# A change to a kernel

A Trainium2 kernel in raw Bass. Each change is traced through the code before it is run; then its result is given, and at the end why.

## The inputs

The reference program's inputs, by name, type and shape:

~~~text
x: float32 [16, 512, 128]
adj: float32 [16, 512, 512]
L0_gnn_eps: float32 [1]
L0_gnn_W1: float32 [128, 256]
L0_gnn_b1: float32 [256]
L0_gnn_W2: float32 [256, 128]
L0_gnn_b2: float32 [128]
L1_gnn_w_se: float32 [3, 128]
L1_gnn_b_se: float32 [3]
L1_gnn_conv1_w: float32 [128, 128, 1]
L1_gnn_bn1_g: float32 [128]
L1_gnn_bn1_b: float32 [128]
L1_gnn_bn1_m: float32 [128]
L1_gnn_bn1_v: float32 [128]
L1_gnn_conv2_w: float32 [128, 128, 17]
L1_gnn_bn2_g: float32 [128]
L1_gnn_bn2_b: float32 [128]
L1_gnn_bn2_m: float32 [128]
L1_gnn_bn2_v: float32 [128]
L1_gnn_w_msg: float32 [128, 128]
L1_gnn_b_msg: float32 [128]
L1_gnn_w_ih: float32 [384, 256]
L1_gnn_b_ih: float32 [384]
L1_gnn_w_hh: float32 [384, 128]
L1_gnn_b_hh: float32 [384]
L2_gnn_W: float32 [128, 128]
L2_gnn_a1: float32 [128]
L2_gnn_a2: float32 [128]
L2_gnn_g1: float32 [512]
L2_gnn_b1: float32 [512]
L2_gnn_g2: float32 [512]
L2_gnn_b2: float32 [512]
L2_gnn_g3: float32 [128]
L2_gnn_b3: float32 [128]
L3_gnn_W_w: float32 [128, 128]
L3_gnn_W_b: float32 [128]
L3_gnn_a_w: float32 [256]
L3_gnn_a_b: float32 [1]
~~~

## The kernel

This version passes the check below. Parts that the changes do not touch are left out, as marked.

~~~python
from contextlib import ExitStack
import numpy as np
import concourse.bass as bass
from concourse import mybir
P = 128
ALU = mybir.AluOpType
ACT = mybir.ActivationFunctionType
AX = mybir.AxisListType
F32 = mybir.dt.float32
F32R = mybir.dt.float32r
I32 = mybir.dt.int32
LN_EPS = 1e-5
# ... lines 13 to 17 left out
COLS = ["b1_0", "b1_1", "bn1_v", "bn2_v", "bn1_g", "bn2_g", "bn1_m", "bn2_m", "bn1_b", "bn2_b",
# ... lines 19 to 21 left out
CI = {n: i for i, n in enumerate(COLS)}
ROWS = ["b2", "b_msg", "W_b"]
RI = {n: i for i, n in enumerate(ROWS)}
class Steps:
    def __init__(self, eng, sem, b, per_batch):
        self.eng, self.sem, self.base, self.per, self.k = eng, sem, b * per_batch, per_batch, 0
    def did(self, ins):
        ins.then_inc(self.sem, 1)
        self.k += 1
    def wait(self):
        self.eng.wait_ge(self.sem, self.base + self.k)
# ... lines 33 to 43 left out
        st.did(eng.scalar_tensor_tensor(out=tmp, in0=y, scalar=-0.5, in1=y, op0=ALU.mult, op1=ALU.mult))
# ... lines 45 to 47 left out
        st.did(eng.scalar_tensor_tensor(out=y, in0=tmp, scalar=1.5, in1=y, op0=ALU.add, op1=ALU.mult))
# ... lines 49 to 61 left out
def norm_shift(pool, st, t, zero):
    st.wait()
    st.did(pool.tensor_tensor(t.a[:, :], t.mv[:, :, 0], t.y[:, :], ALU.mult))
    st.wait()
    st.did(pool.tensor_tensor(t.h[:, :], zero[:, :], t.a[:, :], ALU.subtract))
    st.end()
def norm_apply(eng, sem, dst, src, t):
    for c in range(4):
        eng.tensor_scalar(dst[:, c, :], src[:, c, :], t.mv[:, c, 0:1], t.y[:, c:c + 1],
                          ALU.subtract, ALU.mult).then_inc(sem, 1)
def build(nc, x_tok, x_fm, adj_t, w1, w2, cols, rows, scal, b_se, w_se, conv1, conv2, w_msg, w_ih, w_hh,
          l2_w, l2_wt, l3_w, l3_wt, ident_in, out):
    B, N, D = x_tok.shape
    C = N // P
    TAPS = conv2.shape[1]
    PAD = TAPS // 2
    BN = B * N
    PAIRS = TAPS // 2
    M = N // 2
    L = M + PAD
    with ExitStack() as ctx:
        def sb(name, shape, dt=F32):
            return ctx.enter_context(nc.sbuf_tensor(name, shape, dt))
        def sem(name):
            return ctx.enter_context(nc.semaphore(name))
# ... lines 87 to 90 left out
        def psum(name, shape):
            return ctx.enter_context(nc.psum_tensor(name, shape, F32))
        low = [psum(f"bank{i}", [P, 512]) for i in range(5)]
        wide = psum("wide", [P, 2, 512])
        bank = [*low, wide[:, 0, :], wide[:, 1, :], psum("bank7", [P, 512])]
        def tok(t):
            return t[:, :].rearrange("p (c d) -> p c d", c=C)
        def pair(name, shape):
            return tmp.enter_context(nc.sbuf_tensor(name + "_hi", shape, F32R)), \
                tmp.enter_context(nc.sbuf_tensor(name + "_lo", shape, F32R))
        with ExitStack() as tmp:
            w1p = pair("w1", [P, 2 * D])
            conv1p = pair("conv1", [P, D])
            conv2p = pair("conv2", [P, TAPS + PAIRS, D])
            wihp = pair("wih", [P, 2, 3 * D])
            whhp = pair("whh", [P, 3 * D])
# ... lines 107 to 114 stand in the diff
        adj = sb("adj", [P, B, C, N])
        with ExitStack() as tmp:
            h0p = pair("h0", [P, N])
            x1p = [pair(f"x1_{i}", [P, N]) for i in range(2)]
            c1p = pair("c1", [P, 3, L])
            xcp = pair("xc", [P, N])
            xnp_ = pair("xn", [P, N])
        zT = sb("zT", [P, C, N])
# ... lines 123 to 129 stand in the diff
        t1 = sb("t1", [P, C, B])
        tt1 = sb("tt1", [P, B, C])
        tt1k = sb("tt1k", [P, 2, B, C])
        st3 = sb("st3", [P, B, 6])
        e1 = sb("e1", [P, 2, B * C])
        ejT = sb("ejT", [P, C, B])
        xk = sb("xk", [P, C, D])
        xT = sb("xT", [P, N])
        col = sb("col", [P, len(COLS)])
# ... lines 139 to 144 left out
        ident = sb("ident", [P, P])
        ones = sb("ones", [P, P])
# ... lines 147 to 159 left out
        F_ = sb("F_", [P, (C - 1) * 48 + P], F32R)
# ... lines 161 to 165 left out
        yk = sb("yk", [P, C, D])
# ... lines 167 to 169 left out
        msg = sb("msg", [P, C, D])
        AT = sb("AT", [P, C, N])
        trT = sb("trT", [P, N])
        tzT = sb("tzT", [P, N])
        ghT = sb("ghT", [P, N])
        nT = sb("nT", [P, N])
# ... lines 176 to 196 left out
        nm2 = sb("nm2", [P, 1])
        esum = sb("esum", [P, 1])
        c0 = sb("c0", [P, 1])
        mj = sb("mj", [P, C])
# ... lines 201 to 207 stand in the diff
        mv3 = sb("mv3", [P, 2])
        a3 = sb("a3", [P, 2])
        nmax = sb("nmax", [P, C])
# ... lines 211 to 218 left out
        xcT = trT
        vT = ghT
        LT = AT
        hpT = nT
# ... lines 223 to 226 left out
        s_chunk = [sem(f"s_chunk{c}") for c in range(C)]
        s_adj = sem("s_adj")
        s_ah = sem("s_ah")
# ... lines 230 to 235 stand in the diff
        s_x = sem("s_x")
        s_xf = sem("s_xf")
        s_pre = sem("s_pre")
# ... lines 239 to 285 left out
        s_whk = sem("s_whk")
        s_ec = sem("s_ec")
        s_x2st = sem("s_x2st")
        s_whst = sem("s_whst")
        DIST = [1, 6, 7, 2]
# ... lines 291 to 297 stand in the diff
        EB = [4, 2]
        PA = [yk[:].rearrange("p c d -> p (c d)"), x2k[:].rearrange("p c d -> p (c d)"), x1T[:, 0, :], x1T[:, 1, :]]
        block = ctx.enter_context(nc.Block())
# ... lines 301 to 305 left out
        def iterations(eng, iteration):
            iteration(0, 0, True, False)
            with eng.Fori(0, (B - 2) // 2) as i:
# ... lines 309 to 312 left out
        s_ETc = sem("s_ETc")
        s_eist = sem("s_eist")
        s_mbp = sem("s_mbp")
        s_ps = sem("s_ps")
        s_c0 = sem("s_c0")
# ... lines 318 to 326 stand in the diff
        s_ebcC = sem("s_ebcC")
        s_whl = sem("s_whl")
        s_lC = sem("s_lC")
# ... lines 330 to 347 left out
        s_l3m = sem("s_l3m")
# ... lines 349 to 370 left out
        s_mv4 = sem("s_mv4")
        s_v4 = sem("s_v4")
        s_rt4 = sem("s_rt4")
# ... lines 374 to 379 stand in the diff
        x2f = [flat3(xk), ghT[:, :]]
        posi = [flat3(msg), Sx[:, :]]
        expo = [x2T, ebc[0][:, :]]
        y3T = [AT[:, i, :] for i in (0, 1)]
        gB = [tok(AT[:, i, :]) for i in (2, 3)]
        numT = [zT[:, i, :] for i in (0, 1)]
        y4 = [tok(zT[:, i, :]) for i in (2, 3)]
        hw = tok(PTs[0])
        outk = [outk_[:, :, :], tok(PTs[3])]
        Y3 = [0, 1, 2, 4]
        def carve(tile, sizes):
            at, out_ = 0, []
            for n in sizes:
                out_.append(tile[:, at:at + n])
                at += n
# ... lines 395 to 412 left out
        def raw(at, n):
            first = at < 12 * D
            slot = B - 3 if first else B - 2
            at = at if first else at - 12 * D
# ... lines 417 to 434 left out
        def _(sp):
# ... lines 436 to 441 left out
            for c in range(C):
                sp.dma_start(adj[:, adj_slot(0), c, :], adj_t[0, c * P:(c + 1) * P, :]).then_inc(s_chunk[c], 16)
            sp.dma_start(xT[:], x_fm[0]).then_inc(s_xf, 16)
            for dst, src in ((l2w[:], l2_w), (l3w[:], l3_w),
# ... lines 446 to 450 left out
                sp.dma_start(dst, src).then_inc(s_w, 16)
            sp.dma_start(raw(12 * D, TAPS * D).rearrange("p (k d) -> p k d", d=D), conv2).then_inc(s_w2, 16)
            for dst, src in ((raw(2 * D, D), conv1), (raw(3 * D, 3 * D), w_hh),
                             (raw(6 * D, 6 * D).rearrange("p (q g) -> p q g", q=2),
                              w_ih.rearrange("(q p) g -> p q g", p=P))):
                sp.dma_start(dst, src).then_inc(s_w3, 16)
# ... lines 457 to 460 left out
            def store_wh(b):
                sp.wait_ge(s_whk, 2 * (b + 1))
# ... lines 463 to 477 left out
            sp.wait_ge(s_ETc, 1)
# ... lines 479 to 481 left out
            def load_ebc(b, p, s):
                sp.dma_start(ebc[p][:], ei_dram[b].broadcast_to((P, N))).then_inc(s, 16)
            load_ebc(0, 0, s_ebcC)
            sp.dma_start(whk[:].rearrange("p c d -> p (c d)"), wh_dram[0]).then_inc(s_whl, 16)
# ... lines 486 to 494 stand in the diff
                load_ebc(b, p, s_ebcC)
            load_ebc_again(2, 0)
            def third(t, p, more):
                if more > 1:
                    load_ebc_again(t + 3, 1 - p)
                if more > 0:
                    sp.wait_ge(s_hp, t + 1)
                    sp.dma_start(whk[:].rearrange("p c d -> p (c d)"), wh_dram[t + 1]).then_inc(s_whl, 16)
                sp.wait_ge(s_hpe, t + 1)
                sp.dma_start(hp_dram[t], hpT[:]).then_inc(s_hpst, 16)
            with sp.Fori(0, (B - 4) // 2) as i:
                third(i * 2, 0, 2)
                third(i * 2 + 1, 1, 2)
# ... lines 508 to 537 left out
        def _(pool):
# ... lines 539 to 545 left out
            def x1_low(b, p):
                pool.wait_ge(s_x1T, 2 * (b + 1))
                pool.tensor_tensor(x1p[p][1][:], x1T[:, p, :], x1p[p][0][:].bitcast(F32),
                                   ALU.subtract).then_inc(s_x1l, 1)
            def c1_low(b):
                pool.wait_ge(s_c1T, 4 * b + 1)
                even, odd, later = c1_phases()
                pool.tensor_tensor(c1d[:, 0, 0:L], even, odd, ALU.subtract).then_inc(s_c1l, 1)
                pool.tensor_tensor(c1d[:, 1, 0:L - 1], later, odd[:, 0:L - 1], ALU.subtract).then_inc(s_c1l, 1)
                for k, (whole, n) in enumerate(((c1d[:, 0, :], L), (c1d[:, 1, :], L - 1), (odd, L))):
                    pool.wait_ge(s_c1T, 4 * b + k + 2)
                    pool.tensor_tensor(c1p[1][:, k, 0:n], whole[:, 0:n], c1p[0][:, k, 0:n].bitcast(F32),
                                       ALU.subtract).then_inc(s_c1l, 1)
            def AT_low(b):
                for c in range(C):
                    pool.wait_ge(s_ah, C * b + c + 1)
                    pool.tensor_tensor(ATp[1][:, c, :], AT[:, c, :], ATp[0][:, c, :].bitcast(F32),
                                       ALU.subtract).then_inc(s_al, 1)
# ... lines 564 to 580 left out
            x1_low(0, 0)
            iterations(pool, iteration)
            root(2, B - 1, nb)
            pool.wait_ge(s_nmp, B)
# ... lines 585 to 590 stand in the diff
            root_of_variance(C, s_ps, VAR1)
            def leaky_sum(t, i, c):
                pool.wait_ge(s_lC, LB * t + 2 * (i + 1))
                pool.tensor_tensor(LT[:, c, :], LT[:, c, :], LR[:, c - 2, :], ALU.add).then_inc(s_aC, 1)
            def score(t, i, c):
# ... lines 596 to 601 left out
                pool.tensor_scalar(zT[:, c, :], LT[:, c, :], c2[:, c:c + 1], d2[:, c:c + 1],
                                   ALU.mult, ALU.add).then_inc(s_z, 1)
            leaky_sum(0, 0, 2)
            root_of_variance(C, s_on, VAR2)
# ... lines 606 to 622 left out
            def norm_4(b):
# ... lines 624 to 630 left out
                pool.tensor_tensor(nb4[:, b, :], zero4[:, :], a4[:, b, :], ALU.subtract).then_inc(s_rt4, 1)
# ... lines 632 to 646 left out
        def _(act):
# ... lines 648 to 653 left out
            def hidden(b):
                for h in range(2):
# ... lines 656 to 658 left out
                    act.activation(hidT[:, h, :], bank[3 + h][:], ACT.Relu,
                                   bias=col[:, CI["b1_0"] + h:CI["b1_0"] + h + 1]).then_inc(s_hidr, 1)
# ... lines 661 to 672 left out
            def iteration(t, p, first, last):
# ... lines 674 to 676 left out
                act.activation(c1w[:, PAD:PAD + N], bank[2][:], ACT.Relu, bias=bnbi[:, 0:1],
                               scale=bnsc[:, 0:1]).then_inc(s_c1T, 1)
# ... lines 679 to 706 left out
                act.activation(xcp[0][:], xcT[:], ACT.Relu, bias=bnbi[:, 1:2]).then_inc(s_xc, 1)
                act.activation(xcT[:], xcT[:], ACT.Relu, bias=bnbi[:, 1:2]).then_inc(s_xc, 1)
                act.wait_ge(s_nmp, t + 1)
                act.copy(xnp_[0][:], bank[2][:]).then_inc(s_xn, 1)
# ... lines 711 to 716 left out
                act.activation(ghT[:], bank[7][:], ACT.Identity,
                               bias=col[:, CI["b_hh_n"]:CI["b_hh_n"] + 1]).then_inc(s_gh, 1)
                act.wait_ge(s_gate, GATES * t + 2)
                act.wait_ge(s_xcl, t + 1)
                act.activation(trT[:], bank[4][:], ACT.Tanh, bias=half_b[:, 0:1], scale=0.5).then_inc(s_tr, 1)
                act.wait_ge(s_gate, GATES * t + 3)
                act.activation(tzT[:], bank[5][:], ACT.Tanh, bias=half_b[:, 1:2], scale=0.5).then_inc(s_tz, 1)
                act.wait_ge(s_gru, GRU_STEPS * t + 2)
                act.activation(nT[:], nT[:], ACT.Tanh,
                               bias=col[:, CI["b_ih_n"]:CI["b_ih_n"] + 1]).then_inc(s_n, 1)
# ... lines 727 to 734 left out
            act.copy(ET[:], bank[2][0:B * C, 0:P]).then_inc(s_ETc, 1)
            act.wait_ge(s_l3p, 2)
            act.copy(l3m[:, 0:D], bank[3][:, 0:D]).then_inc(s_l3m, 1)
            act.copy(l3m[:, D:], ident[:, P - 1:P]).then_inc(s_l3m, 1)
            for k in range(2):
                act.activation(v34c[:, k:k + 1], bank[6][:, k:k + 1], ACT.Identity, bias=v34[:, k:k + 1],
                               scale=-1.0 / D).then_inc(s_l3m, 1)
            def normed(b, p, c, s):
                act.activation(LT[:, c, :], ebc[p][:], ACT.Identity, bias=tt1[:, b, c:c + 1],
                               scale=s1[:, c:c + 1]).then_inc(s, 1)
            act.wait_ge(s_ps, STAT1)
            def leaky_parts(b, p, c, relu, s):
# ... lines 747 to 763 stand in the diff
                    if isinstance(b, int) and b == 1 and i > 1:
                        act.wait_ge(s_zd, i - 1)
                    elif isinstance(b, int) and b == 1:
# ... lines 767 to 773 left out
            def keep_shares(t, first):
# ... lines 775 to 777 left out
                act.copy(shares[:], bank[6][:]).then_inc(s_rc, 1)
            def third(t, p, first, second, last):
                for c in range(C):
                    act.wait_ge(s_mx, C * t + c + 1)
                    if not first:
                        act.wait_ge(s_pt, C * t)
                    act.activation(PTs[c][:], bank[c][:], ACT.Exp, bias=nmax[:, c:c + 1],
                                   accum_out=rsum[:, c:c + 1]).then_inc(s_ex, 1)
                if not first:
# ... lines 787 to 793 stand in the diff
            third(0, 0, True, False, False)
            third(1, 1, False, True, False)
            with act.Fori(0, (B - 4) // 2) as i:
                third(i * 2 + 2, 0, False, False, False)
                third(i * 2 + 3, 1, False, False, False)
            third(B - 2, 0, False, False, True)
            third(B - 1, 1, False, False, True)
            keep_shares(B - 1, False)
            act.wait_ge(s_st3, STAT3)
            def positive(b):
# ... lines 804 to 806 left out
                act.activation(posi[b % 2], hT[b % 2], ACT.Relu, bias=a3[:, 1:2], scale=a3[:, 0:1]).then_inc(s_elu, 1)
            def negative(b):
                act.activation(expo[b % 2], hT[b % 2], ACT.Exp, bias=a3[:, 1:2], scale=a3[:, 0:1]).then_inc(s_elu, 1)
            def head_e(b):
# ... lines 811 to 813 left out
                act.activation(eE[:, b, :], q3[:, b, 0, :], ACT.Exp, bias=ec[:, 0:1]).then_inc(s_efx, 1)
                act.activation(gB[b % 2][:, :, D - 1], q3[:, b, 1, :], ACT.Exp, bias=ec[:, 1:2]).then_inc(s_efx, 1)
            def weigh(b):
                act.wait_ge(s_rf, 2 * (b + 1))
                for c in range(C):
                    act.activation(gB[b % 2][:, c, 0:D - 1], bank[Y3[b % 4]][:, c * D:(c + 1) * D - 1], ACT.Identity,
                                   bias=nb3[:, b, c:c + 1], scale=rF[:, b, c:c + 1]).then_inc(s_g, 1)
            def keep_num(b):
# ... lines 822 to 824 left out
                act.copy(numT[b % 2], bank[3][:]).then_inc(s_numc, 1)
            def divide(b):
# ... lines 827 to 829 left out
                for c in range(C):
                    act.activation(hw[:, c, :], weighed(c)[:, 0:D], ACT.Copy, scale=fw[:, b, 2, c:c + 1]).then_inc(s_hw, 1)
# ... lines 832 to 846 left out
        def _(dve):
# ... lines 848 to 947 left out
            def iteration(t, p, first, last):
# ... lines 949 to 975 left out
                for c0_, c1, src in msg_psum():
                    ins = dve.tensor_tensor(msg[:, c0_:c1], src[:, :, 0:D], row[:, RI["b_msg"]:RI["b_msg"] + 1, :]
# ... lines 978 to 1071 left out
            st.wait()
            st.did(dve.tensor_tensor(e1[:, 1, :], e1[:, 0, :], e1[:, 0, :], ALU.mult))
            st.did(dve.tensor_reduce(mj[:], ejT[:], AX.X, ALU.add))
            st.wait()
            st.did(dve.tensor_scalar(mj[:], mj[:], 1.0 / B, None, ALU.mult))
            st.wait()
# ... lines 1078 to 1083 left out
            st.wait()
# ... lines 1085 to 1087 left out
            st.wait()
            st.did(dve.tensor_tensor(djq[:], djq[:], dj[:], ALU.mult))
            st.did(dve.tensor_tensor(nm2[:], mtot[:], mtot[:], ALU.mult))
            st.wait()
            st.did(dve.tensor_reduce(vj[:], djq[:], AX.X, ALU.add))
            st.did(dve.scalar_tensor_tensor(out=vare[:], in0=vare[:], scalar=1.0 / BN, in1=nm2[:], op0=ALU.mult,
                                            op1=ALU.subtract))
            st.wait()
            st.did(dve.tensor_scalar(vj[:], vj[:], 1.0 / B, vare[:, 0:1], ALU.mult, ALU.add))
            st.wait()
            st.did(dve.tensor_scalar(lv[:], vj[:], LN_EPS, None, ALU.add))
            assert st.k == VAR1
            st.did(dve.tensor_scalar(t1[:], dj[:], mtot[:, 0:1], None, ALU.subtract))
            keep_wh(B - 1)
            dve.wait_ge(s_pw, 1)
            st.did(dve.tensor_tensor(s1[:], lr[:], col[:, CI["g1_0"]:CI["g1_0"] + C], ALU.mult))
            st.wait()
            st.did(dve.tensor_tensor(t1[:], t1[:], s1[:].rearrange("p (c a) -> p c a", a=1).broadcast_to((P, C, B)),
                                     ALU.mult))
            st.wait()
            st.did(dve.tensor_tensor(tt1[:], t1[:].rearrange("p c b -> p b c"),
# ... lines 1109 to 1115 stand in the diff
            dve.tensor_tensor(vu[:], s1[:], s1[:], ALU.mult).then_inc(s_lk, 1)
            dve.wait_ge(s_lk, 5)
# ... lines 1118 to 1136 stand in the diff
            s2.did(dve.scalar_tensor_tensor(out=vl[:], in0=mv2[:, :, 1], scalar=1 - SLOPE * SLOPE, in1=vl[:],
                                            op0=ALU.mult, op1=ALU.add))
            s2.wait()
            s2.did(dve.scalar_tensor_tensor(out=mn[:], in0=mn[:], scalar=2 * SLOPE * (1 - SLOPE), in1=mv2[:, :, 0],
                                            op0=ALU.mult, op1=ALU.mult))
            s2.did(dve.tensor_scalar(ml[:], mv2[:, :, 0], 1 - SLOPE, None, ALU.mult))
            s2.wait()
            s2.did(dve.tensor_tensor(lv[:], vl[:], mn[:], ALU.add))
            assert s2.k == VAR2
            dve.scalar_tensor_tensor(out=ml[:], in0=be1, scalar=SLOPE, in1=ml[:], op0=ALU.mult,
                                     op1=ALU.add).then_inc(s_ml, 1)
            dve.wait_ge(s_pw, 2)
            s2.did(dve.tensor_tensor(c2[:], lr[:], col[:, CI["g2_0"]:CI["g2_0"] + C], ALU.mult))
            s2.wait()
            dve.wait_ge(s_ml, 1)
            s2.did(dve.tensor_tensor(d2[:], c2[:], ml[:], ALU.mult))
            s2.wait()
            dve.tensor_tensor(d2[:], col[:, CI["be2_0"]:CI["be2_0"] + C], d2[:], ALU.subtract).then_inc(s_st2, 1)
# ... lines 1155 to 1161 left out
            def row_max(t, c, first):
# ... lines 1163 to 1165 left out
                dve.tensor_reduce(nmax[:, c:c + 1], bank[c][:], AX.X, ALU.max, negate=True).then_inc(s_mx, 1)
            def row_shares(t, first):
# ... lines 1168 to 1170 left out
                dve.reciprocal(rrec[:], rsum[:]).then_inc(s_rr, 1)
# ... lines 1172 to 1178 left out
            def masked(t, c):
                dve.wait_ge(s_pt, C * t + c + 1)
                dve.tensor_tensor(PA[c], bank[PB[c]][:], adj[:, t, c, :], ALU.mult).then_inc(s_pa, 1)
            def third_stats(t):
                dve.wait_ge(s_hpe, t + 1)
                dve.bn_stats(st3[:, t, :], hpT[:]).then_inc(s_hps, 1)
            def third(t, first, second, last):
                for c in range(C):
                    row_max(t, c, first)
                if not first and not second:
                    third_stats(t - 2)
                if not last:
                    for c in range(2):
                        third_leaky(t + 1, c)
                row_shares(t, first)
                masked(t, 0)
                if not first:
# ... lines 1196 to 1202 stand in the diff
                dve.wait_ge(s_st2, 1)
                dve.tensor_scalar(zT[:, c, :], LT[:, c, :], c2[:, c:c + 1], d2[:, c:c + 1],
# ... lines 1205 to 1211 stand in the diff
            product_out(B - 1, False)
            third_stats(B - 1)
            s3 = Steps(dve, s_st3, 0, STAT3)
            dve.wait_ge(s_hps, B)
            s3.did(dve.bn_aggr(mv3[:], st3[:, :, :].rearrange("p b s -> p (b s)")))
            s3.wait()
            s3.did(dve.tensor_scalar(lv[:, 0:1], mv3[:, 1:2], LN_EPS, None, ALU.add))
            dve.wait_ge(s_pw, 3)
            s3.did(dve.tensor_tensor(a3[:, 0:1], lr[:, 0:1], col[:, CI["g3"]:CI["g3"] + 1], ALU.mult))
            s3.wait()
            s3.did(dve.tensor_tensor(lt[:, 0:1], a3[:, 0:1], mv3[:, 0:1], ALU.mult))
            s3.wait()
            s3.did(dve.tensor_tensor(a3[:, 1:2], col[:, CI["b3"]:CI["b3"] + 1], lt[:, 0:1], ALU.subtract))
# ... lines 1225 to 1232 left out
            def stats_3(b):
                dve.wait_ge(s_y3t, b + 1)
                for c in range(C):
                    dve.bn_stats(bn3[:, b % 2, c, :], tok(bank[Y3[b % 4]])[:, c, :]).then_inc(s_bs3, 1)
                for c in range(C):
                    dve.wait_ge(s_bs3, C * b + c + 1)
                    dve.bn_aggr(mv3k[:, b, c, :], bn3[:, b % 2, c, :]).then_inc(s_mv3, 1)
# ... lines 1240 to 1254 left out
            def weights(b):
                dve.wait_ge(s_wd, b + 1)
                whole = wide[:, :, 0:2 * (D + 1)].rearrange("p g (c k) -> p g c k", k=D + 1)[:, :, :, D]
# ... lines 1258 to 1303 left out
        def _(pe):
            def mm(out_, w, x, start, stop):
                return pe.matmul(out_, w, x, start=start, stop=stop)
# ... lines 1307 to 1310 left out
            def turn4(dst, src):
                for c in range(C):
                    ins = pe.transpose(dst[:, c * P:(c + 1) * P], src[:, c * P:(c + 1) * P], ident[:])
                return ins
            def flat(t):
                return t[:].rearrange("p c d -> p (c d)")
            def keep_awake(dst, n):
                for _ in range(n):
                    mm(dst[:, P:2 * P], ones[:], ones[:], True, True)
            def aggregate(b):
# ... lines 1321 to 1324 left out
                for c in range(C):
                    if alone:
                        pe.wait_ge(s_chunk[c], 16)
                    ins = mm(bank[4][:], xk[:, c, :], adj[:, adj_slot(b), c, :], c == 0, c == C - 1)
# ... lines 1329 to 1358 left out
            def third_in(b):
# ... lines 1360 to 1364 left out
                for c in range(C):
                    ins = mm(wh_psum(c), vT[:, c * P:(c + 1) * P], l2wt[:], True, True)
                ins.then_inc(s_wh, 1)
            def iteration(t, p, first, last):
# ... lines 1369 to 1371 left out
                for c0_, c1, dst in msg_psum():
                    for c in range(c0_, c1):
                        ins = mm(dst[:, c - c0_], xT1[:, c * P:(c + 1) * P], wmsg[:], True, True)
# ... lines 1375 to 1389 left out
                def conv(part, k0, k1):
                    taps = (range(0, TAPS, 2), range(1, TAPS, 2), [*range(TAPS, TAPS + PAIRS), TAPS - 1])[part]
                    dst = (bank[0][:, 0:M], bank[0][:, M:], bank[1][:, M:])[part]
                    pe.wait_ge(s_c1l, 5 * t + part + 3)
                    for k in range(k0, min(k1, len(taps))):
                        ins = mm3(dst, [w[:, taps[k], :] for w in conv2p], [x[:, part, k:k + M] for x in c1p],
# ... lines 1396 to 1399 left out
                for c in range(C):
                    ins = pe.transpose(bank[6][:, c * P:(c + 1) * P], F_[:, c * 48:c * 48 + P].bitcast(F32), ident[:])
# ... lines 1402 to 1424 left out
                for c in range(C):
                    pe.wait_ge(s_al, C * t + c + 1)
                    ins = mm3(bank[2][:], [m[:, c, :] for m in msgp], [a[:, c, :] for a in ATp], c == 0, c == C - 1)
# ... lines 1428 to 1460 left out
            mm(bank[7][:, 4:6], AT[:, 0, 0:P], a34, True, True).then_inc(s_prep, 1)
# ... lines 1462 to 1464 left out
            mm(bank[7][:, 8:8 + D + 2], ones[:], l2wt[:], True, True).then_inc(s_prep, 1)
            keep_awake(bank[2], 21)
            turn_x1(0)
            keep_awake(bank[2], 4)
# ... lines 1469 to 1471 left out
            mm(bank[0][:, 0:1], ones[:], esum[:], True, True).then_inc(s_c0p, 1)
            keep_awake(bank[3], 18)
            turn_v(B - 1)
            third_in(B - 1)
            keep_awake(bank[3], 12)
            pe.wait_ge(s_ps, 3)
            mm(bank[0][:, 0:2 * B * C], ones[:], e1[:, :, :].rearrange("p k n -> p (k n)"), True, True).then_inc(s_mbp, 1)
            pe.transpose(bank[2][0:B * C, 0:P], e1[:, 0, :], ident[:]).then_inc(s_ET, 1)
            pe.wait_ge(s_fold, 2)
# ... lines 1481 to 1497 stand in the diff
                    pe.wait_ge(s_ex, C * t)
                for i, k in enumerate(TURNS):
                    if not first:
                        pe.wait_ge(s_z, C * t + i - 1)
# ... lines 1502 to 1505 left out
                    for c in range(C):
                        ins = pe.transpose(bank[c][:, k * P:(k + 1) * P], zT[:, k, c * P:(c + 1) * P], ident[:])
                        if i == C - 1:
                            ins.then_inc(s_zt, 1)
            def third_turn_back(t, first):
                for c in range(C):
# ... lines 1512 to 1515 left out
                    for k in range(C):
                        if c == 0:
                            pe.wait_ge(s_ex, C * t + k + 1)
                        ins = pe.transpose(bank[PB[c]][:, k * P:(k + 1) * P], PTs[k][:, c * P:(c + 1) * P], ident[:])
                    ins.then_inc(s_pt, 1)
            def shares_out(t):
                pe.wait_ge(s_rr, t + 1)
                pe.wait_ge(s_pa, C * t + 3)
                for c in range(C):
                    ins = pe.transpose(bank[6][:, c * P:(c + 1) * P], rrec[:, c:c + 1].broadcast_to((P, P)), ident[:])
                ins.then_inc(s_rb, 1)
            def third_product(t, first, last=False):
# ... lines 1528 to 1530 left out
                for c in range(C):
# ... lines 1532 to 1534 left out
                    ins = mm(bank[7][:], whk[:, c, :], PA[c], c == 0, c == C - 1)
                ins.then_inc(s_hp, 1)
# ... lines 1537 to 1551 left out
            def head_turn(b):
# ... lines 1553 to 1558 left out
                for c in range(C):
                    ins = mm(bank[7][:, 2 * c:2 * c + 2], y3T[b % 2][:, c * P:(c + 1) * P], v34c[:], True, True)
                ins.then_inc(s_ef, 1)
            def tail_num(b):
                if b > 0:
                    pe.wait_ge(s_numc, b)
                for c in range(C):
                    pe.wait_ge(s_g, C * b + c + 1)
                    ins = mm(bank[3][:], gB[b % 2][:, c, :], adj[:, b, c, :], c == 0, c == C - 1)
                ins.then_inc(s_num, 1)
            def tail_weigh(b):
# ... lines 1570 to 1572 left out
                for c in range(C):
                    ins = mm(weighed(c), numT[b % 2][:, c * P:(c + 1) * P], l3m[:], True, True)
# ... lines 1575 to 1587 left out
def kernel(**inputs):
# ... lines 1589 to 1591 left out
    B, N, D = a["x"].shape
# ... lines 1593 to 1627 left out
~~~

## The check

Each version is built for the chip and then run in the instruction-level simulator with its race detector on. The run must end, and the outputs must be finite and agree with the reference within bounds. A version can fail by a data race, a semaphore race, a deadlock, NaN or inf, wrong values, a read of memory that it has not written, or a refusal by the build. The simulator fills memory that was never written with NaN and refuses most reads of bytes that still belong to an earlier tile.

## Change 1, to the kernel above

~~~diff
--- before.py
+++ after.py
@@ -107,8 +107,11 @@
             w2s = tmp.enter_context(nc.sbuf_tensor("w2s", [P, 2, D], F32))
             wmsg = tmp.enter_context(nc.sbuf_tensor("wmsg", [P, D + 3], F32))
             ATp = pair("AT", [P, C, N])
-            msgp = pair("msg", [P, C, D])
+            with ExitStack() as last_tmp:
+                msgp = [last_tmp.enter_context(nc.sbuf_tensor(f"msg_{n}", [P, C, D], F32R)) for n in ("hi", "lo")]
+            values = tmp.enter_context(nc.sbuf_tensor("values", [P, B * C * 4 * 5 + P], F32R))
         WSLOTS = 8
+        EARLY = 4
         RING = B - WSLOTS
         def adj_slot(b):
             return (b + 2 * RING - WSLOTS) % RING + WSLOTS
@@ -123,7 +126,14 @@
         PTs = [sb(f"PT{i}", [P, N]) for i in range(C)]
         ebc = [sb(f"ebc{i}", [P, N]) for i in range(2)]
         outk_ = sb("outk", [P, C, D])
-        st2_ = sb("st2", [P, C, B, 6])
+        moment = sb("moment", [P, B, 3])
+        lower = sb("lower", [P, B, 3])
+        turned = sb("turned", [P, C, B, 5])
+        sgn = sb("sgn", [P, C])
+        kept = sb("kept", [P, C])
+        rs1 = sb("rs1", [P, C])
+        dead = sb("dead", [P, C])
+        xsum = sb("xsum", [P, 2, C])
         ET = sb("ET", [B * C, P])
         dj = sb("dj", [P, C, B])
         djq = sb("djq", [P, C, B])
@@ -201,7 +211,6 @@
         vj = sb("vj", [P, C])
         s1 = sb("s1", [P, C])
         s1k = sb("s1k", [P, 2, C])
-        st2 = st2_
         mv2 = sb("mv2", [P, C, 2])
         c2 = sb("c2", [P, C])
         d2 = sb("d2", [P, C])
@@ -230,6 +239,7 @@
         s_al = sem("s_al")
         s_mh = sem("s_mh")
         s_adj2 = sem("s_adj2")
+        s_adj3 = sem("s_adj3")
         s_w2 = sem("s_w2")
         s_w3 = sem("s_w3")
         s_split = sem("s_split")
@@ -291,7 +301,7 @@
         STAT3 = 5
         STAT1 = 21
         VAR1 = 17
-        VAR2 = C + 5
+        VAR2 = 31 + 5
         LB = 2 + 2 * 2
         TURNS = (2, 3, 0, 1)
         PB = [4, 5, 6, 4]
@@ -318,9 +328,18 @@
         s_c0p = sem("s_c0p")
         s_pw = sem("s_pw")
         s_lk = sem("s_lk")
-        s_lB = sem("s_lB")
-        s_bB = sem("s_bB")
-        s_eb = sem("s_eb")
+        s_V = sem("s_V")
+        s_Vlo = sem("s_Vlo")
+        s_tau = sem("s_tau")
+        s_tb = sem("s_tb")
+        s_iD = sem("s_iD")
+        s_iA = sem("s_iA")
+        s_sD = sem("s_sD")
+        s_sA = sem("s_sA")
+        s_ev = sem("s_ev")
+        s_gt = sem("s_gt")
+        s_R = sem("s_R")
+        s_m = sem("s_m")
         s_ml = sem("s_ml")
         s_mC = sem("s_mC")
         s_st2 = sem("s_st2")
@@ -374,6 +393,24 @@
         s_n4 = sem("s_n4")
         s_out = [sem(f"s_out{i}") for i in range(2)]
         s_on = sem("s_on")
+        GROUP = 4
+        GBANK = [0, 1, 3, 7]
+        TB = [4, 2, 5]
+        Q = 5
+        def value_block(b, c):
+            at = (b * C + c) * GROUP * Q
+            return values[:, at:at + P]
+        def value_columns(q):
+            size = C * GROUP * Q + Q
+            for g in range(B // GROUP):
+                rows = values[:, g * GROUP * C * GROUP * Q + q:][:, 0:GROUP * size]
+                yield rows.rearrange("p (b r) -> p b r", r=size)[:, :, 0:C * GROUP * Q].rearrange(
+                    "p b (c k) -> p b c k", k=GROUP * Q)[:, :, :, 0]
+        def of_group(k, g):
+            return e1[:, k, g * GROUP * C:(g + 1) * GROUP * C].rearrange("p (b c) -> p b c", c=C)
+        def above(b, c):
+            return ATp[b % 2][:, c, :]
+        group_rows = [yk[:].rearrange("p c d -> p (c d)"), trT[:, :]]
         def flat3(t):
             return t[:, :, :].rearrange("p c d -> p (c d)")
         hT = [xT[:, :], trT[:, :]]
@@ -486,9 +523,12 @@
             sp.wait_ge(s_gate, GATES * B)
             sp.wait_ge(s_ebcC, 16)
             load_ebc(1, 1, s_ebcC)
-            with sp.Fori(0, WSLOTS) as i:
+            with sp.Fori(0, EARLY) as i:
                 sp.dma_start(adj[:, i], adj_t[i].rearrange("(c p) i -> p c i", p=P)).then_inc(s_adj2, 16)
             store_x2(B - 1)
+            sp.wait_ge(s_gt, B // GROUP)
+            with sp.Fori(EARLY, WSLOTS) as i:
+                sp.dma_start(adj[:, i], adj_t[i].rearrange("(c p) i -> p c i", p=P)).then_inc(s_adj3, 16)
             def load_ebc_again(b, p):
                 sp.wait_ge(s_lC, LB * (b - 1))
                 sp.wait_ge(s_ebcC, 16 * b)
@@ -585,6 +625,18 @@
             last_col = ident[:, P - 1:P].broadcast_to((P, P))
             pool.tensor_tensor(fold, ident[:], last_col, ALU.subtract).then_inc(s_fold, 1)
             pool.tensor_tensor(pick, ident[:], last_col, ALU.mult).then_inc(s_fold, 1)
+            pool.memset(values[:].bitcast(F32), 0.0).then_inc(s_V, 1)
+            pool.wait_ge(s_V, 1)
+            pool.wait_ge(s_ps, 4)
+            for q, k in ((1, 0), (3, 1)):
+                for g, dst in enumerate(value_columns(q)):
+                    pool.tensor_copy(dst, of_group(k, g)).then_inc(s_V, 1)
+            for g, dst in enumerate(value_columns(0)):
+                pool.tensor_copy(dst, ones[:, 0:GROUP * C].rearrange("p (b c) -> p b c", c=C)).then_inc(s_Vlo, 1)
+            pool.wait_ge(s_V, 1 + 2 * (B // GROUP))
+            for q, k in ((1, 0), (3, 1)):
+                for g, (hi, lo) in enumerate(zip(value_columns(q), value_columns(q + 1))):
+                    pool.tensor_tensor(lo, of_group(k, g), hi.bitcast(F32), ALU.subtract).then_inc(s_Vlo, 1)
             def root_of_variance(t, after, steps):
                 pool.wait_ge(after, steps)
                 pool.tensor_tensor(lr[:, 0:t], lv[:, 0:t], power[:, 0:t], ALU.pow).then_inc(s_pw, 1)
@@ -747,17 +799,25 @@
                 for k, (dst, f) in enumerate(((LT[:, c, :], ACT.Identity), (relu, ACT.Relu))):
                     act.activation(dst, ebc[p][:], f, bias=tt1k[:, k, b, c:c + 1],
                                    scale=s1k[:, k, c:c + 1]).then_inc(s, 1)
-            def stats_tiles(b):
-                act.wait_ge(s_eb, b + 1)
-                for c in range(C):
-                    if b > 1:
-                        act.wait_ge(s_bB, C * (b - 2) + c + 1)
-                    act.activation((LT, zT)[b % 2][:, c, :], bank[EB[b % 2]][:], ACT.Relu, bias=tt1[:, b, c:c + 1],
-                                   scale=s1[:, c:c + 1]).then_inc(s_lB, 1)
+            def upper_tiles(b):
+                act.wait_ge(s_iD, 2 * (b + 1))
+                if b > 1:
+                    act.wait_ge(s_sA, b - 1)
+                for c in range(2, C):
+                    act.activation(above(b, c), bank[TB[b % 3]][:], ACT.Sign, bias=e1[:, 0, b * C + c:b * C + c + 1],
+                                   scale=-1.0).then_inc(s_iA, 1)
+            def sums_out(g):
+                act.wait_ge(s_sA, GROUP * (g + 1))
+                if g > 1:
+                    act.wait_ge(s_gt, g - 1)
+                act.copy(group_rows[g % 2], bank[GBANK[g]][:]).then_inc(s_ev, 1)
             for b in range(B):
-                stats_tiles(b)
+                upper_tiles(b)
                 if b == 3:
                     x2_t(B - 1)
+                if b % GROUP == 1 and b > GROUP:
+                    sums_out(b // GROUP - 1)
+            sums_out(B // GROUP - 1)
             def normed_all(b, p):
                 act.wait_ge(s_ebcC, 16 * (b + 1))
                 for i, c in enumerate(TURNS):
@@ -787,7 +847,6 @@
                     keep_shares(t - 1, second)
                 if not last:
                     normed_all(t + 2, p)
-            act.wait_ge(s_bB, C * (B - 1))
             act.wait_ge(s_lk, 4)
             normed_all(0, 0)
             normed_all(1, 1)
@@ -1109,7 +1168,16 @@
                                      col[:, CI["be1_0"]:CI["be1_0"] + C].rearrange("p (a c) -> p a c", a=1)
                                      .broadcast_to((P, B, C)), ALU.add))
             st.end()
+            dve.tensor_scalar(rs1[:], s1[:], 0.0, 1e-30, ALU.is_equal, ALU.mult).then_inc(s_tau, 1)
+            dve.wait_ge(s_tau, 1)
+            dve.tensor_tensor(rs1[:], rs1[:], s1[:], ALU.add).then_inc(s_tau, 1)
+            dve.wait_ge(s_tau, 2)
+            dve.reciprocal(rs1[:], rs1[:]).then_inc(s_tau, 1)
             st.wait()
+            dve.wait_ge(s_tau, 3)
+            dve.scalar_tensor_tensor(out=t1[:], in0=tt1[:].rearrange("p b c -> p c b"), scalar=-1.0,
+                                     in1=rs1[:].rearrange("p (c a) -> p c a", a=1).broadcast_to((P, C, B)),
+                                     op0=ALU.mult, op1=ALU.mult).then_inc(s_tau, 1)
             for k, part in enumerate((SLOPE, 1 - SLOPE)):
                 dve.tensor_scalar(s1k[:, k, :], s1[:], part, None, ALU.mult).then_inc(s_lk, 1)
                 dve.tensor_scalar(tt1k[:, k], tt1[:], part, None, ALU.mult).then_inc(s_lk, 1)
@@ -1118,19 +1186,94 @@
             dve.tensor_tensor(vu[:], vu[:], vj[:], ALU.mult).then_inc(s_lk, 1)
             dve.wait_ge(s_lk, 6)
             dve.tensor_scalar(vl[:], vu[:], SLOPE * SLOPE, LN_EPS, ALU.mult, ALU.add).then_inc(s_lk, 1)
-            def count_batch(b):
-                for c in range(C):
-                    dve.wait_ge(s_lB, C * b + c + 1)
-                    dve.bn_stats(st2[:, c, b, :], (LT, zT)[b % 2][:, c, :]).then_inc(s_bB, 1)
+            be1 = col[:, CI["be1_0"]:CI["be1_0"] + C]
+            chunk_sums = bank[0][:, 0:2 * B * C].rearrange("p (k b c) -> p k b c", k=2, c=C)
+            for dst, whole, n in ((moment, float(N), C), (lower, N / 2.0, 2)):
+                dve.memset(dst[:, :, 0], whole).then_inc(s_m, 1)
+                dve.tensor_reduce(dst[:, :, 1:3].rearrange("p b k -> p k b"), chunk_sums[:, :, :, 0:n], AX.X,
+                                  ALU.add).then_inc(s_m, 1)
+            dve.tensor_scalar(sgn[:], s1[:], 0.0, 2.0, ALU.is_ge, ALU.mult).then_inc(s_m, 1)
+            dve.tensor_scalar(kept[:], be1, 0.0, None, ALU.max).then_inc(s_m, 1)
+            dve.wait_ge(s_m, 6)
+            dve.tensor_scalar(sgn[:], sgn[:], 1.0, None, ALU.subtract).then_inc(s_m, 1)
+            shifted = dj
+            def lower_tiles(b):
+                dve.wait_ge(s_tb, b + 1)
+                if b > 1:
+                    dve.wait_ge(s_sD, b - 1)
+                for c in range(2):
+                    dve.tensor_scalar(above(b, c), bank[TB[b % 3]][:], e1[:, 0, b * C + c:b * C + c + 1], 2.0,
+                                      ALU.is_lt, ALU.mult).then_inc(s_iD, 1)
+            def sums_kept(g):
+                dve.wait_ge(s_gt, g + 1)
+                dve.tensor_copy(turned[:, :, g * GROUP:(g + 1) * GROUP, :].rearrange("p c b q -> p c (b q)"),
+                                tok(bank[GBANK[g]])[:, :, 0:GROUP * Q]).then_inc(s_R, 1)
+            def wide4(t):
+                return t.rearrange("p (c a r) -> p c a r", a=1, r=1).broadcast_to((P, C, B, 3))
+            def per_c(t, n):
+                return t.rearrange("p (c a) -> p c a", a=1).broadcast_to((P, C, n))
             for b in range(B):
-                count_batch(b)
+                lower_tiles(b)
                 if b == 0:
                     finish_x2(B - 1)
-            dve.wait_ge(s_bB, C * B)
+                    dve.tensor_tensor(shifted[:], tt1[:].rearrange("p b c -> p c b"), per_c(kept[:], B),
+                                      ALU.subtract).then_inc(s_m, 1)
+                if b % GROUP == 0 and b > GROUP:
+                    sums_kept(b // GROUP - 2)
+            for g in range(B // GROUP - 2, B // GROUP):
+                sums_kept(g)
+            twice = [xT[:, k * C * B:(k + 1) * C * B].rearrange("p (c b) -> p c b", b=B) for k in range(3)]
+            part = [nT[:, k * C * B:(k + 1) * C * B].rearrange("p (c b) -> p c b", b=B) for k in range(4)]
+            both_ = xT[:, 3 * C * B:5 * C * B].rearrange("p (k c b) -> p k c b", k=2, b=B)
+            def per_b(t, k):
+                return t[:, :, k].rearrange("p (a b) -> p a b", a=1).broadcast_to((P, C, B))
+            dve.wait_ge(s_R, B // GROUP)
+            dve.wait_ge(s_m, 8)
             s2 = Steps(dve, s_on, 0, VAR2 + 2)
-            be1 = col[:, CI["be1_0"]:CI["be1_0"] + C]
-            for c in range(C):
-                s2.did(dve.bn_aggr(mv2[:, c, :], st2[:, c, :, :].rearrange("p b s -> p (b s)")))
+            s2.did(dve.tensor_tensor(part[1], turned[:, :, :, 1], turned[:, :, :, 2], ALU.add))
+            s2.did(dve.tensor_tensor(part[2], turned[:, :, :, 3], turned[:, :, :, 4], ALU.add))
+            s2.did(dve.tensor_tensor(part[0], turned[:, :, :, 0], per_b(lower, 0), ALU.subtract))
+            s2.wait()
+            for k in (1, 2):
+                s2.did(dve.tensor_tensor(part[k], part[k], per_b(lower, k), ALU.subtract))
+            s2.did(dve.tensor_tensor(part[0], part[0], per_c(sgn[:], B), ALU.mult))
+            s2.wait()
+            for k in (1, 2):
+                s2.did(dve.tensor_tensor(part[k], part[k], per_c(sgn[:], B), ALU.mult))
+            s2.did(dve.tensor_tensor(twice[0], part[0], per_b(moment, 0), ALU.add))
+            s2.wait()
+            for k in (1, 2):
+                s2.did(dve.tensor_tensor(twice[k], part[k], per_b(moment, k), ALU.add))
+            s2.did(dve.tensor_tensor(part[0], twice[0], shifted[:], ALU.mult))
+            s2.did(dve.tensor_scalar(part[3], twice[0], -1.0, 2.0 * N, ALU.mult, ALU.add))
+            s2.wait()
+            s2.did(dve.tensor_tensor(part[1], twice[1], per_c(s1[:], B), ALU.mult))
+            s2.did(dve.tensor_tensor(part[2], twice[2], per_c(s1[:], B), ALU.mult))
+            s2.did(dve.tensor_tensor(twice[1], twice[1], shifted[:], ALU.mult))
+            s2.did(dve.tensor_reduce(dead[:], part[3], AX.X, ALU.add))
+            s2.wait()
+            s2.did(dve.tensor_tensor(both_[:, 0], part[1], part[0], ALU.add))
+            s2.did(dve.tensor_tensor(part[2], part[2], twice[1], ALU.add))
+            s2.did(dve.tensor_tensor(dead[:], dead[:], kept[:], ALU.mult))
+            s2.wait()
+            s2.did(dve.tensor_tensor(part[2], part[2], per_c(s1[:], B), ALU.mult))
+            s2.did(dve.tensor_tensor(part[1], both_[:, 0], shifted[:], ALU.mult))
+            s2.did(dve.tensor_tensor(rs1[:], dead[:], kept[:], ALU.mult))
+            s2.wait()
+            s2.did(dve.tensor_tensor(both_[:, 1], part[2], part[1], ALU.add))
+            s2.wait()
+            s2.did(dve.tensor_reduce(xsum[:], both_, AX.X, ALU.add))
+            s2.wait()
+            s2.did(dve.tensor_tensor(xsum[:, 0], xsum[:, 0], dead[:], ALU.subtract))
+            s2.did(dve.tensor_tensor(xsum[:, 1], xsum[:, 1], rs1[:], ALU.add))
+            s2.wait()
+            s2.did(dve.tensor_scalar(xsum[:], xsum[:], 0.5 / BN, None, ALU.mult))
+            s2.wait()
+            s2.did(dve.tensor_tensor(mv2[:, :, 1], xsum[:, 0], xsum[:, 0], ALU.mult))
+            s2.did(dve.tensor_tensor(mv2[:, :, 0], xsum[:, 0], kept[:], ALU.add))
+            s2.wait()
+            s2.did(dve.tensor_tensor(mv2[:, :, 1], xsum[:, 1], mv2[:, :, 1], ALU.subtract))
+            assert s2.k == VAR2 - 5
             s2.wait()
             dve.wait_ge(s_lk, 7)
             s2.did(dve.tensor_tensor(mn[:], mv2[:, :, 0], be1, ALU.subtract))
@@ -1196,7 +1339,7 @@
                     product_out(t - 1, second)
                 for c in range(1, C):
                     masked(t, c)
-            dve.wait_ge(s_adj2, 16 * WSLOTS)
+            dve.wait_ge(s_adj2, 16 * EARLY)
             for c in range(2):
                 third_leaky(0, c)
                 dve.wait_ge(s_mC, c + 1)
@@ -1205,7 +1348,10 @@
                                   ALU.mult, ALU.add).then_inc(s_zd, 1)
             third(0, True, False, False)
             third(1, False, True, False)
-            with dve.Fori(2, B - 1) as t:
+            with dve.Fori(2, EARLY) as t:
+                third(t, False, False, False)
+            dve.wait_ge(s_adj3, 16 * (WSLOTS - EARLY))
+            with dve.Fori(EARLY, B - 1) as t:
                 third(t, False, False, False)
             third(B - 1, False, False, True)
             third_stats(B - 2)
@@ -1481,17 +1627,49 @@
             mm(bank[3][:, 0:D], fold, l3wt[:], True, False)
             mm(bank[3][:, 0:D], pick, row[:, RI["W_b"], :], False, True).then_inc(s_l3p, 1)
             mm(bank[6][:, 0:2], ones[:], v34[:], True, True).then_inc(s_l3p, 1)
-            pe.wait_ge(s_ETc, 1)
-            for b in range(B):
-                if b > 1:
-                    pe.wait_ge(s_lB, C * (b - 1))
-                if b == 3:
-                    pe.wait_ge(s_l3m, 4)
+            keep_awake(bank[4], 30)
+            def spread_threshold(b):
+                if b > 2:
+                    pe.wait_ge(s_iA, 2 * (b - 2))
+                for c in range(C):
+                    ins = pe.transpose(bank[TB[b % 3]][:, c * P:(c + 1) * P], t1[:, c, b:b + 1].broadcast_to((P, P)),
+                                       ident[:])
+                ins.then_inc(s_tb, 1)
+            def sum_tile(b, c):
+                return mm(bank[GBANK[b // GROUP]][:], value_block(b, c), above(b, c),
+                          b % GROUP == 0 and c == 0, b % GROUP == GROUP - 1 and c == C - 1)
+            def sum_lower(b):
+                for c in range(2):
+                    pe.wait_ge(s_iD, 2 * b + c + 1)
+                    ins = sum_tile(b, c)
+                ins.then_inc(s_sD, 1)
+            def sum_upper(b):
+                for c in range(2, C):
+                    pe.wait_ge(s_iA, 2 * b + c - 1)
+                    ins = sum_tile(b, c)
+                ins.then_inc(s_sA, 1)
+            def turn_sums(g):
+                pe.wait_ge(s_ev, g + 1)
+                turn4(bank[GBANK[g]], group_rows[g % 2]).then_inc(s_gt, 1)
+            pe.wait_ge(s_tau, 4)
+            pe.wait_ge(s_m, 4)
+            pe.wait_ge(s_whk, 2 * B)
+            pe.wait_ge(s_l3m, 4)
+            spread_threshold(0)
+            spread_threshold(1)
+            pe.wait_ge(s_Vlo, 3 * (B // GROUP))
+            for b in range(B + 1):
+                if b < B:
+                    sum_lower(b)
+                if b == 0:
                     turn_x2(B - 1)
-                for c in range(C):
-                    of_chunk = e1[:, 0, b * C + c:b * C + c + 1].broadcast_to((P, P))
-                    ins = pe.transpose(bank[EB[b % 2]][:, c * P:(c + 1) * P], of_chunk, ident[:])
-                ins.then_inc(s_eb, 1)
+                if b + 2 < B:
+                    spread_threshold(b + 2)
+                if b > 0:
+                    sum_upper(b - 1)
+                if b % GROUP == 3 and b > GROUP:
+                    turn_sums(b // GROUP - 1)
+            turn_sums(B // GROUP - 1)
             keep_awake(bank[3], 46)
             def third_turn(t, first):
                 if not first:
~~~

### Trace

1. Inventory, in diff order.
- Allocation: `msgp` goes into `last_tmp`, which closes before `values` is allocated, so `values` takes its bytes. `EARLY = 4` is new.
- `st2_` gives way to `moment`, `lower`, `turned`, `sgn`, `kept`, `rs1`, `dead`, `xsum`; `st2` goes.
- Semaphores: `s_lB`, `s_bB`, `s_eb` go; `s_adj3`, `s_V`, `s_Vlo`, `s_tau`, `s_tb`, `s_iD`, `s_iA`, `s_sD`, `s_sA`, `s_ev`, `s_gt`, `s_R`, `s_m` come. `VAR2` becomes 36.
- Helpers: `GBANK = [0, 1, 3, 7]`, `TB = [4, 2, 5]`, `Q = 5`, the `values` views, `above` (on `ATp`), `group_rows` (on `yk`, `trT`).
- sp: adj slots 0 to 3 on `s_adj2`, slots 4 to 7 after `s_gt` on `s_adj3`.
- pool: fills `values`. act: `upper_tiles`, `sums_out`. dve: thresholds, moments, `lower_tiles`, `sums_kept`, a new `s2` chain, split adj waits. pe: `spread_threshold`, sums, `turn_sums`; the `s_ETc` wait goes.

2. Who still reads `msgp` when pool runs `pool.memset(values[:].bitcast(F32), 0.0)`? Its last reader is the `msgp` × `ATp` product on pe into `bank[2]`. act copies that bank after `s_nmp` ≥ t + 1, and pool stands behind `pool.wait_ge(s_nmp, B)`. The increment of `s_nmp` is left out, but its use fits the completion of that product. No conflict shows.

3. Does the `values` indexing keep tiles apart? Four `GBANK` entries fit B = 16; take C = 4. Block (b, c) starts at 20·(4b + c). `value_columns(q)` lands at 320g + q + 85b' + 20c, with b' the batch within its group. Relative to block (4g + b', c) that is column 5b' + q, below 20. Output rows 0 to 19 therefore hold only their own tile's sums, and later rows hold finite surplus. The last block ends at 1260 + 128 = 1388, inside 1408. `s_V` counts 1 + 8 = 9, as waited for; `s_Vlo` counts 4 + 8 = 12, as pe waits for.

4. Does the arithmetic give the ReLU sums? dve writes 2·[t < e] for two chunks, and act writes Sign(e − t) for the other two. The total is 2A − S_upper. Subtracting `lower` gives 2A − S. Multiplying by `sgn` and adding `moment` gives 2A, or 2(S − A) for a negative slope. `rs1` guards a zero slope with 1e-30. The `s2` steps count 3+3+3+4+4+3+3+1+1+2+1+2+1 = 31, matching `assert s2.k == VAR2 - 5`.

5. Is the removed `pe.wait_ge(s_ETc, 1)` missed? `spread_threshold(1)` writes `bank[2]`, which act reads into `ET`. pe now waits on `s_l3m` ≥ 4, whose increments follow that copy on act. The Trainium skill's page on PSUM says the ScalarE queue is strict FIFO, so the copy is done. The `s_whk` wait holds back the wh banks. `bank[0]` holds the chunk sums until `s_m` ≥ 4, which is the second reduce; pe waits for exactly that before the first sum.

6. Do the threshold banks rotate safely? `spread_threshold(3)` reuses `bank[4]` behind `s_iA` ≥ 2, so `upper_tiles(0)` is done, and that waited on `s_iD` ≥ 2. A middle trip, `spread_threshold(9)`, waits for 14, covering batch 6, the previous user of `TB[0]`. The last, 15, waits for 26, covering batch 12. The two readers of one bank are serialized by `act.wait_ge(s_iD, 2 * (b + 1))`.

7. Are the `above` buffers reused only after their reads? dve at b = 2 waits for `s_sD` ≥ 1, and act for `s_sA` ≥ 1. At b = 15 both wait for 14, meaning batch 13. Those are the previous users of the same parity.

8. Can the loop deadlock? act runs `sums_out(0)` after `upper_tiles(5)`; it needs `s_sA` ≥ 4, reached at pe trip 4. pe turns group 0 on trip 7, group 1 on 11, group 2 on 15 and group 3 after the loop. dve keeps group 0 after `lower_tiles(8)` and group 1 after `lower_tiles(12)`. Each wait refers to something earlier in the pipeline, so no cycle appears in the printed lines.

9. Do the adj loads overwrite live scratch? Slots 4 to 7 follow `sp.wait_ge(s_gt, B // GROUP)`, after all sum matmuls. Slots 0 to 3 come early, so `ATp` must lie above 32 KiB; that depends on TAPS. dve's reads are split at t = 4 with `s_adj3` ≥ 64. Nothing can be decided against it.

10. Who protects the transposed sums until dve has copied them? `turn4(bank[GBANK[g]], group_rows[g % 2]).then_inc(s_gt, 1)` writes them, and `dve.tensor_copy(turned[...], tok(bank[GBANK[g]])[:, :, 0:GROUP * Q])` reads them and increments `s_R`. The only wait on `s_R` is dve's own `dve.wait_ge(s_R, B // GROUP)`. Other engines must then be ordered some other way before writing banks 0, 1, 3 or 7.

11. Which write to those banks comes next on pe? After `turn_sums(B // GROUP - 1)` stands the unchanged `keep_awake(bank[3], 46)`, that is `mm(dst[:, P:2 * P], ones[:], ones[:], True, True)`. `bank[3]` is `GBANK[2]`. Group 2's transposes land there at trip 15 and are read by `sums_kept(2)`, whose chunk c = 1 is columns 128 to 147. The keep-awake products overwrite columns 128 to 255 with 128.0.

12. Is there an indirect order? After `turn_sums(2)`, pe runs `sum_upper(15)` (`s_iA` up to 32) and `turn_sums(3)` (`s_ev` ≥ 4). act reaches `s_ev` = 4 through `s_sA` ≥ 16, `s_gt` ≥ 2 and `upper_tiles(15)`, which needs `s_iD` ≥ 32. That is `lower_tiles(15)`, which dve runs before `for g in range(B // GROUP - 2, B // GROUP): sums_kept(g)`. None of these waits follows the read of `bank[3]`. So pe's write and dve's read of one bank are unordered, at the same addresses. The Trainium skill's PSUM page also makes a TensorE write beside a VectorE read of one bank and quadrant a collision.

13. Would timing hide it? dve's copy may usually finish while act makes its last copy, so values could come out right. That leaves the pair unordered all the same, and a race detector judges the order. The old code did not have this pair: its statistics read SBUF tiles, and its `bank[3]` reader, the `l3m` copy, was covered by `s_l3m`.

14. Forecast: the one fault found is the missing order between dve's `sums_kept(2)` and pe's `keep_awake(bank[3], 46)`, absent on every schedule. Wrong values would need an unlucky schedule and rank below it. Space grows by a few hundred bytes. The layout of `ATp` against slots 0 to 3 is open, but would also be a race. A data race on PSUM bank 3 is expected.

Verdict before the run: it fails with a data race (chance of passing: 8 in 100).

### Result

The version failed with a data race.

~~~text
PsumBankConflict: PSUM bank conflict (core 0): PE WRITE(bank3) and the earlier DVE READ(bank3) both use PSUM bank 3, partitions 0-31, and nothing orders them: the earlier instruction is DVE instruction #1158 and engine PE is only synchronized with DVE instructions through #1157.
Prior Instruction I-3006 : DVE TensorCopy wait:S[s_gt]>=3 out=[dt.float32@turned_set+40:[[320, 128], [80, 4], [1, 20]]] in=[dt.float32@bank3_set:[[512, 128], [128, 4], [1, 20]]]  update:S[s_R]++1
Current Instruction I-5632 :  PE Matmult out=[dt.float32@bank3_set+128:[[512, 128], [1, 128]]] in=[dt.float32@ones_set:[[128, 128], [1, 128]], dt.float32@ones_set:[[128, 128], [1, 128]]] start_tensor_calc=True stop_tensor_calc=True tile_size=(128, 128) tile_position=(0, 0) 
~~~

## Trying a fix

Steps 10 to 12 found this. DVE #1158, waiting `s_gt` >= 3, is `sums_kept(2)`; I-5632 is `keep_awake(bank[3], 46)`, and PE knows DVE only through #1157. PE must wait on `s_R`; the full count `B // GROUP` covers the other `GBANK` copies too.

~~~diff
--- before.py
+++ after.py
@@ -1671,4 +1671,5 @@
                     turn_sums(b // GROUP - 1)
             turn_sums(B // GROUP - 1)
+            pe.wait_ge(s_R, B // GROUP)
             keep_awake(bank[3], 46)
             def third_turn(t, first):
~~~

All four `turn_sums` precede the wait on PE, and DVE's four `sums_kept` need nothing that PE issues after it, so `s_R` reaches 4 without a cycle. No increment of `s_R` stays uncounted and no space is added. What remains is a hidden later fault, such as scratch reuse in the third phase or the numerical bounds, which the stopped run never reached. Chance of passing: 80 in 100.

The patched version passed the check.

The pass confirms that waiting for dve's copies orders the pair in the simulator; the patched version was not run on a chip. The patch cures the fault. Count 3 would do for bank 3; the fourth also holds the dummy products behind group 3's copy out of bank 7. "PE must wait on `s_R`" is too strong: a bank without unordered readers would also do.

## Why change 1 failed

The rule, from the message and the PSUM page: two engines on one bank and quadrant need an order. Before the change, statistics went through banks 4 and 2 (`EB`), and `pe.wait_ge(s_l3m, 4)` covered the act copy out of bank 3. On a chip the overlap would be harmful: the PSUM page gives `PSUM_COLLISION` and wrong data, and sums could be overwritten. Whether timing hides it was not run.

The trace in hindsight. Steps 10 to 12 decided it and hold: step 12 followed pe's waits back to `lower_tiles(15)`, just before the read. The message's strides of 320 and 80 confirm C = 4 and B = 16 as taken in step 3. Step 3's "only their own tile's sums" is loose: each of rows 0 to 19 adds the four chunk tiles of one batch.

Step 2 and the wh banks in step 5 rest on left-out lines, and step 13's remark on usual timing is a guess. The passing run of the patched version settles, for the simulator, step 9's doubt about `ATp` under slots 0 to 3; no second fault showed in the check.

To carry over. When a change gives a PSUM bank a new access, look for every later access to the same bank and quadrant by another engine, unchanged warm-up matmuls included, and trace whether that engine's waits, direct or through other engines, reach past the new access; a semaphore that only the engine of the new access awaits does not by itself order the other engine.
